# A change to a kernel

A Trainium2 kernel in raw Bass. Each change is traced through the code before it is run; then its result is given, and at the end why.

## The inputs

From the reference program:

~~~python
kernel_name = 'mk_gnn_ffn_d1_gnn_r16_f12fc8'
~~~

The reference program's inputs, by name, type and shape:

~~~text
x: float32 [6250, 256]
src: int32 [106250]
dst: int32 [106250]
edge_attr_4: float32 [106250, 4]
L0_gnn_mlp_w: float32 [5, 512, 256]
L0_gnn_mlp_b: float32 [5, 256]
L0_gnn_ew1: float32 [5, 1, 128]
L0_gnn_ew2: float32 [5, 3, 128]
L0_gnn_bn_g: float32 [5, 256]
L0_gnn_bn_b: float32 [5, 256]
L0_ffn_Wr: float32 [256, 8]
L0_ffn_W1s: float32 [256, 1024]
L0_ffn_b1s: float32 [1024]
L0_ffn_W2s: float32 [1024, 256]
L0_ffn_b2s: float32 [256]
L0_ffn_W1p: float32 [8, 256, 1024]
L0_ffn_b1p: float32 [8, 1024]
L0_ffn_W2p: float32 [8, 1024, 256]
L0_ffn_b2p: float32 [8, 256]
~~~

## The kernel

This version passes the check below. Parts that the changes do not touch are left out, as marked.

~~~python
from contextlib import ExitStack
import concourse.bass as bass
from concourse import mybir
F32 = mybir.dt.float32
BF16 = mybir.dt.bfloat16
I32 = mybir.dt.int32
ALU = mybir.AluOpType
ACT = mybir.ActivationFunctionType
AX_X = mybir.AxisListType.X
ds = bass.ds
P = 128
K = 4
GG = 4
R = 4
# ... lines 15 to 20 left out
def build(nc, x, src, dst, attr, mlp_w, mlp_b, ew1, ew2, bn_g, bn_b,
          wr, w1s, b1s, w2s, b2s, w1p, b1p, w2p, b2p, out):
    N, D = x.shape
    E = src.shape[0]
    L = mlp_w.shape[0]
    X = wr.shape[1]
    F = w1s.shape[1]
    A = attr.shape[1]
    KD = D // P
# ... lines 30 to 35 left out
    COLS = CB * P
# ... lines 37 to 42 left out
    TB = 2
# ... lines 44 to 62 left out
    with ExitStack() as ctx:
        def sb(name, shape, dt=F32):
            return ctx.enter_context(nc.sbuf_tensor(name, shape, dt))
        def sem(name):
            return ctx.enter_context(nc.semaphore(name))
        bank = ctx.enter_context(nc.psum_tensor("bank", [P, 8, 512], F32))
# ... lines 69 to 71 left out
        iota_row = sb("iota_row", [P, P])
# ... lines 73 to 83 left out
        iota_bf = arena[:, (2 + A) * COLS:(2 + A) * COLS + P // 2].bitcast(BF16)
# ... lines 85 to 91 left out
        high_parts = resid[:, :, :].rearrange("p t d -> p (t d)").bitcast(BF16).rearrange("p (t d) -> p t d", d=2 * D)
# ... lines 93 to 136 left out
        RADIX = NT + 1
# ... lines 138 to 266 left out
        class Norm:
# ... lines 268 to 279 left out
            def turn(self, pe, t, s):
                pe.wait_ge(self.ready, t + 1)
                pe.wait_ge(self.placed, t + 1)
                for k in range(KD):
                    mm = pe.transpose(bank[:, self.banks[s], k * P:(k + 1) * P],
                                      self.rows[:, s, k * P:(k + 1) * P], ident[:])
                mm.then_inc(self.turned, 1)
# ... lines 287 to 291 left out
        def tile_pairs(engine, body, rest=0):
# ... lines 293 to 309 left out
        with nc.Block() as block:
# ... lines 311 to 328 left out
            def _(pool):
                pool.memset(ident[:], 0.0).then_inc(pre_p, 1)
                pool.wait_ge(pre_p, 1)
                pool.affine_select(out=ident[:], in_=ident[:], compare_op=ALU.not_equal, fill=1.0, base=0,
                                   pattern=[[-1, P]], channel_multiplier=1).then_inc(consts, 1)
                imp = dict(allow_small_or_imprecise_dtypes=True)
                pool.iota(iota_row[:], [[1, P]], 0, 0, **imp).then_inc(consts, 1)
                pool.iota(iota_bf, [[1, P]], 0, 0, **imp).then_inc(consts, 1)
# ... lines 337 to 359 left out
            def _(dve):
                n = [0]
                def link(ins):
                    n[0] += 1
                    ins.then_inc(prep_v, 1)
# ... lines 365 to 376 left out
                dve.tensor_tensor(act_lo, c_lo.unsqueeze(1).to_broadcast([P, NT, CB]),
                                  tile_at_end.unsqueeze(2).to_broadcast([P, NT, CB]), ALU.is_lt)
                link(dve.tensor_tensor(act_hi, c_hi.unsqueeze(1).to_broadcast([P, NT, CB]),
                                       tile_at.unsqueeze(2).to_broadcast([P, NT, CB]), ALU.is_ge))
                link(dve.tensor_tensor(act_lo, act_lo, act_hi, ALU.mult))
                link(dve.tensor_tensor(act_hi, act_lo, chunk_up.unsqueeze(1).to_broadcast([P, NT, CB]), ALU.mult))
                link(dve.tensor_tensor(act_lo, act_lo, chunk_down.unsqueeze(1).to_broadcast([P, NT, CB]),
# ... lines 384 to 402 left out
                link(dve.tensor_tensor(fits[:], triples(last_c, 2), starts, ALU.subtract))
# ... lines 404 to 411 left out
                link(dve.tensor_tensor(off_w, dst_w, triples(neg_base[:], 2).unsqueeze(2).to_broadcast([P, NTR, LOOK]),
# ... lines 413 to 417 left out
                link(dve.scalar_tensor_tensor(cell, cell, trash[:], valid, ALU.subtract, ALU.mult))
                link(dve.tensor_scalar(cell, cell, trash[:], None, ALU.add))
                link(dve.tensor_tensor(clash, cell[:, :, here], cell[:, :, 2 * WIN:3 * WIN], ALU.is_equal))
                link(dve.tensor_tensor(same, dst_w[:, :, here], dst_w[:, :, 3 * WIN:4 * WIN], ALU.is_equal))
# ... lines 422 to 427 left out
                for j in range(1, WIN):
                    last = dve.tensor_tensor(equal_of(j).rearrange("p i (d j) -> p i d j", j=j),
                                             cell[:, :, :].rearrange("p i (d j) -> p i d j", j=WIN)[:, :, :, 0:j],
                                             cell[:, :, WIN + j:WIN + j + 1].unsqueeze(3).to_broadcast([P, NTR, LAGS, j]),
                                             ALU.is_equal)
                link(last)
                dve.memset(same[:, :, 0], 0.0)
                for j in range(1, WIN):
                    last = dve.tensor_reduce(same[:, :, j], equal_of(j), AX_X, ALU.add)
                link(last)
# ... lines 438 to 441 left out
                link(dve.scalar_tensor_tensor(same, cell[:, :, here], trash[:],
                                              light[:].unsqueeze(2).to_broadcast([P, NTR, WIN]), ALU.subtract, ALU.mult))
# ... lines 444 to 448 left out
                for t in range(NT):
                    last = dve.bn_aggr(ln_mv[:, t, :], ln_stats[:, t, :])
                link(last)
# ... lines 452 to 459 left out
                def count(t, s):
                    for h in range(2):
                        dve.wait_ge(counted, 2 * t + h + 1)
                        dve.tensor_tensor(hot_lo[h], iota_bf.unsqueeze(1).to_broadcast([P, CG, P]),
                                          lo_b[:, ds(t * (2 * CG) + h * CG, CG)].unsqueeze(2).to_broadcast([P, CG, P]),
                                          ALU.is_equal).then_inc(hot_ready, 1)
                    dve.tensor_tensor(hot_hi[:, :, 0:NT], iota_bf[:, 0:NT].unsqueeze(1).to_broadcast([P, CG, NT]),
                                      hi_b[:, ds(t * (2 * CG) + CG, CG)].unsqueeze(2).to_broadcast([P, CG, NT]),
                                      ALU.is_equal).then_inc(hot_ready, 1)
# ... lines 469 to 473 left out
                link(dve.tensor_tensor(deg1, deg_steps[:, 0:NT], deg_steps[:, 1:RADIX], ALU.subtract))
# ... lines 475 to 483 left out
            def _(act):
# ... lines 485 to 496 left out
                def count(t, s):
# ... lines 498 to 501 left out
                    for c in range(CG):
                        last = act.activation(step_hi[:, c, 0:RADIX], iota_row[:, 0:RADIX], ACT.Sign,
                                              bias=hi_half[:, ds(t * (2 * CG) + c, 1)], scale=-1.0)
                    last.then_inc(step_ready, 1)
# ... lines 506 to 509 left out
            def _(pe):
# ... lines 511 to 522 left out
                def count(t, s):
                    if not isinstance(t, int) or t < NT:
                        first_norm.turn(pe, t, s)
                    for h in range(2):
# ... lines 527 to 529 left out
                        for c in range(CG):
                            mm = pe.matmul(bank[:, 4, 0:RADIX] if h == 0 else bank[:, 7, 0:NT], hot_lo[h][:, c, :],
                                           step_hi[:, c, 0:RADIX] if h == 0 else hot_hi[:, c, 0:NT],
                                           start=False, stop=False)
                        mm.then_inc(counted, 1)
# ... lines 535 to 565 left out
        with nc.Block() as block:
            @block.sync
            def _(sp):
# ... lines 569 to 572 left out
                with nc.allow_non_contiguous_dma(reason="one word a row"):
                    sp.dma_start(rows0[:, HW // 2:W0 // 2].rearrange("(t p) a -> p t a", p=P),
                                 dinv[:].bitcast(I32).unsqueeze(2)).then_inc(row0_stored, 16)
# ... lines 576 to 587 left out
            def _(dve):
                def link(ins):
                    plan_links[0] += 1
                    ins.then_inc(plan_v, 1)
                    dve.wait_ge(plan_v, plan_links[0])
                def whole(i):
# ... lines 594 to 596 left out
                    for u in range(min(4, NT - i * 4)):
                        t = i * 4 + u
                        last = dve.tensor_scalar(row0_f[:, i % 2, u, :], resid[:, t, :], row0_scale[:, t:t + 1],
                                                 row0_shift[:, t:t + 1], ALU.mult, ALU.add)
                    last.then_inc(row0_v, 1)
                def rest(i):
# ... lines 603 to 605 left out
                    dve.tensor_tensor(row0_f[:, i % 2, 0:nt, :], row0_f[:, i % 2, 0:nt, :],
                                      high_parts[:, i * 4:i * 4 + nt, 0:D], ALU.subtract).then_inc(row0_rest, 1)
                def low(i):
                    nt = min(4, NT - i * 4)
                    dve.wait_ge(row0_mid, i + 1)
                    dve.tensor_tensor(low_parts[:, i * 4:i * 4 + nt, :], row0_f[:, i % 2, 0:nt, :],
                                      high_parts[:, i * 4:i * 4 + nt, D:2 * D], ALU.subtract).then_inc(row0_lo, 1)
# ... lines 613 to 625 left out
                def groups(into, last, first):
                    w = into.shape[1]
                    link(dve.scalar_tensor_tensor(span[:, 0:w], last, float(K), first, ALU.add, ALU.subtract))
# ... lines 629 to 633 left out
                def chosen(into, base, flag):
                    link(dve.tensor_scalar(into, base, -float(FAR), None, ALU.add))
# ... lines 636 to 647 left out
                link(dve.tensor_tensor(base_m[:], triples(neg_base[:], 2), triples(neg_base[:], 1), ALU.subtract))
# ... lines 649 to 651 left out
                link(dve.tensor_tensor(n_2, n_2, light[:], ALU.subtract))
# ... lines 653 to 655 left out
                link(dve.tensor_tensor(start_3, start_3, triples(first_z, 2), ALU.subtract))
# ... lines 657 to 671 left out
                link(dve.tensor_tensor(total[:, 3:4], total[:, 2:3], total[:, 1:2], ALU.subtract))
# ... lines 673 to 676 left out
            def _(act):
                def high(i):
                    nt = min(4, NT - i * 4)
                    act.wait_ge(row0_v, i + 1)
                    act.activation(high_parts[:, i * 4:i * 4 + nt, 0:D], row0_f[:, i % 2, 0:nt, :], ACT.Copy)\
                        .then_inc(row0_hi, 1)
                def middle(i):
                    nt = min(4, NT - i * 4)
                    act.wait_ge(row0_rest, i + 1)
                    act.activation(high_parts[:, i * 4:i * 4 + nt, D:2 * D], row0_f[:, i % 2, 0:nt, :], ACT.Copy)\
# ... lines 687 to 699 left out
                    turn_edges(pe, i)
        room = [0]
        def graph(n):
            room[0] += n
            assert room[0] <= 3 * SET + 1024
            return sets[:, room[0] - n:room[0]]
        GW = W0 + AP3 + 2
        assert NT * D // 2 == graph(NT * D // 2).shape[1]
        GOT0 = R * K * GW // 2
        GOT = R * K * HW // 2
        ring = graph(max(GOT, GOT0))
        got0 = ring[:, 0:GOT0].bitcast(BF16).rearrange("p (j d) -> p j d", d=GW)
        got0_words = ring[:, 0:GOT0].bitcast(I32).rearrange("p (j d) -> p j d", d=GW // 2)
        got = ring[:, 0:GOT].bitcast(BF16).rearrange("p (j d) -> p j d", d=HW)
        row_rest = ring[:, 0:4 * 2 * D].rearrange("p (s t d) -> p s t d", s=4, t=2)
        hot_room = row_out[:, :, :, :].rearrange("p a b d -> p (a b d)").bitcast(BF16)
        got_flat = ring[:, 0:GOT].bitcast(BF16)
        got0_flat = ring[:, 0:GOT0].bitcast(BF16)
        hot_flat, hot_2_flat = (hot_room[:, n * R * K * P:(n + 1) * R * K * P] for n in range(2))
        hot, hot_2 = (hot_room[:, n * R * K * P:(n + 1) * R * K * P].rearrange("p (j n) -> p j n", n=P) for n in range(2))
        dense_in_sb = arena[:, 2 * COLS:2 * COLS + NT * P // 2].bitcast(BF16)
        assert NT * P // 2 <= A * COLS
# ... lines 722 to 727 stand in the diff
        attr_got = graph(R * K * A).rearrange("p (j a) -> p j a", a=A)
        index = sb("index", [P, R * K], I32)
        summed = sb("summed", [P, D + AP3])
        edge_sum = sb("edge_sum", [P, NT, AP3])
        MIX_AT = (2 + A) * COLS + P // 2
        summed_t = arena[:, MIX_AT:MIX_AT + KD * 3 * P].rearrange("p (k n) -> p k n", k=KD)
        assert MIX_AT + KD * 3 * P <= arena.shape[1]
        bn_rec = graph(KD * (NTR + 1) * 6).rearrange("p (k t s) -> p k t s", k=KD, s=6)
        bn_mv = sb("bn_mv", [P, KD, 2])
        bn_var = sb("bn_var", [P, KD])
        bn_std = sb("bn_std", [P, KD])
        bn_inv = sb("bn_inv", [P, KD])
        bn_scale = sb("bn_scale", [P, KD])
        bn_prod = sb("bn_prod", [P, KD])
        bn_shift = sb("bn_shift", [P, KD])
        BT = 4
        NB = NT // BT + 1
        NPAIR = NT // 2 + 1
        WA = D + AP3
        working = [NT * D // 2]
        def work(n):
# ... lines 749 to 761 left out
        edge_off = by_tile(work(EW))
        edge_lo = work(EW // 2).bitcast(BF16)
        edge_hi = by_tile(work(EW // 2).bitcast(BF16))
        edge_at = by_tile(work(EW // 2).bitcast(BF16))
        spread = work(2 * LG * P // 2).bitcast(BF16).rearrange("p (s n) -> p s n", s=2)
        picked_e = work(WIN * NT).rearrange("p (j h) -> p j h", h=NT)
        edge_hi_i = by_tile(work(EW).bitcast(I32))
        scale_e = work(WIN)
        attr_e = work(2 * WIN * A).rearrange("p (s j a) -> p s j a", s=2, a=A)
        attr_p = work(WIN * AP3 // 2).bitcast(BF16).rearrange("p (j a) -> p j a", a=AP3)
        dinv_p = work((PARTS * NT + 1) // 2).bitcast(BF16)[:, 0:PARTS * NT].rearrange("p (n t) -> p n t", n=PARTS)
        dinv_r = work(NT)
        ident_b = work(P // 2).bitcast(BF16)
        lane = work(1)
        edge_hot = hot_room[:, 0:WIN * P].rearrange("p (j n) -> p j n", n=P)
        hi_hot = hot_room[:, WIN * P:WIN * (P + NT)].rearrange("p (j h) -> p j h", h=NT)
        def look_bank(i, h):
            return bank[:, (2, 6)[i % 2] + h, 0:HALF_W * NT]
        layer_in = sem("layer_in")
        mix_ready = sem("mix_ready")
        mix_made = sem("mix_made")
        index_ready = sem("index_ready")
        gathered = [sem(f"gathered{r}") for r in range(R)]
        landed = sem("landed")
        hot_in = sem("hot_in")
        attr_v = sem("attr_v")
        dense_early = sem("dense_early")
        dense_late = sem("dense_late")
        dense_used = sem("dense_used")
        take_v = sem("take_v")
        x_back = [sem(f"x_back{i}") for i in range(2)]
        pad_zero = sem("pad_zero")
        group_done = sem("group_done")
        rows_hi = sem("rows_hi")
        rows_mid = sem("rows_mid")
        rows_lo = sem("rows_lo")
        sum_done = sem("sum_done")
        sum_taken = sem("sum_taken")
        sum_turned = sem("sum_turned")
        sum_placed = sem("sum_placed")
        mixed = sem("mixed")
        mixed_taken = sem("mixed_taken")
        attr_in_ring = sem("attr_in_ring")
        edge_win = sem("edge_win")
        edge_set = sem("edge_set")
        spread_in = sem("spread_in")
        spread_taken = sem("spread_taken")
        spread_far = sem("spread_far")
        spread_used = sem("spread_used")
        picked_v = sem("picked_v")
# ... lines 812 to 843 left out
        with nc.Block() as block:
            @block.sync
            def _(sp):
# ... lines 847 to 857 left out
                def layer(l, first, final):
                    with placed(sp, mybir.EngineType.SP, 0, steps_h, 0):
                        now = sp.snap(quad, min_val=0, max_val=MAX_ALL)
                        for r in range(R):
                            sp.wait_ge(gathered[r], now * (16 * K) + 16 * K)
                            if not first:
# ... lines 864 to 879 left out
                    for i in range(NB - 1):
# ... lines 881 to 884 left out
                        sp.dma_start(to[:, :, 0:2 * D], high_parts[:, i * BT:i * BT + nt, :]).then_inc(rows_stored[i % 4], 16)
# ... lines 886 to 894 left out
                for rows_of, count in fill:
                    for a in range(0, count, FILL):
                        u = min(FILL, count - a) // P
                        sp.dma_start(rows_of[a:a + u * P, :].rearrange("(p u) d -> p u d", u=u),
                                     zero[:].bitcast(F32).unsqueeze(1).to_broadcast([P, u, D])).then_inc(slots_zero, 16)
# ... lines 900 to 903 left out
            def _(pool):
# ... lines 905 to 908 left out
                def layer(l, first, final):
                    if not first:
# ... lines 911 to 913 left out
                    with placed(pool, mybir.EngineType.Pool, 0, steps_h, 0):
                        now = pool.snap(quad, min_val=0, max_val=MAX_ALL)
                        for r in range(R):
                            pool.wait_ge(index_ready, now * R + (r + 1))
                            gated(pool)
                            if not first:
                                pool.wait_ge(group_done, now * R + (r + 1))
                                gated(pool)
                            for j in range(r * K, r * K + K):
                                pool.indirect_dma_start(
                                    got0_words[:, j, 0:W0 // 2] if first else got[:, j, :], None, rows0 if first else rows,
# ... lines 925 to 930 left out
                    for p in range(NPAIR):
# ... lines 932 to 934 left out
                        pool.tensor_copy(high_parts[:, p * 2:p * 2 + w, D:2 * D], row_rest[:, p % 4, 0:w, :])\
# ... lines 936 to 938 left out
            def _(act):
                g = counter(act, "act_group")
                col = counter(act, "act_column")
                def indices(first):
                    now = act.snap(g, min_val=0, max_val=MAX_ALL)
                    c = act.snap(col, min_val=0, max_val=COLS - K)
                    act.wait_ge(group_done if first else landed, now + 1)
                    gated(act)
                    act.activation(index[:, ds(now % R * K, K)], src_col[:, ds(c, K)], ACT.Copy).then_inc(index_ready, 1)
                    if first:
# ... lines 949 to 954 left out
                def layer(l, first, final):
                    def relu_h(t, n):
                        act.wait_ge(mixed, l * NT + t + n + 1)
                        gated(act)
                        for k in range(KD):
                            last = act.activation(feat_t[:, k, nodes(t, n)], bank[:, MIX[k], 0:n * P], ACT.Relu,
                                                  bias=layer_b[:, ds(l, 1), k])
                        last.then_inc(mixed_taken, n)
                    def keep_mix():
                        act.wait_ge(mix_ready, l + 1)
                        act.activation(edge_mix[0:AP3, :], bank[0:AP3, 4, 0:D], ACT.Copy).then_inc(mix_made, 1)
# ... lines 966 to 969 left out
                    def load_late(i):
                        if isinstance(i, int) and i == 0 and not first:
# ... lines 972 to 982 left out
                    def triple(i, head):
                        n = start_h(i, 0)
                        with act.Fori(0, n):
                            indices(first)
# ... lines 987 to 989 left out
                        indices(first)
                        n = start_h(i, 2)
                        with act.Fori(0, n):
                            indices(first)
                        indices(first)
                        n = start_h(i, 4)
                        with act.Fori(0, n):
                            indices(first)
# ... lines 998 to 1000 left out
                    def partly_dense():
                        triple(0, True)
                        with placed(act, mybir.EngineType.Activation, 1, NTR, 0) as i:
                            triple(i, False)
                        n = start_h(NTR, 0)
                        with act.Fori(0, n):
                            indices(first)
                        indices(first)
                        relu_h(NT - 4, 3)
                        relu_h(NT - 1, 1)
                    partly_dense()
                    act.wait_ge(var_ready, l + 1)
                    act.activation(bn_std[:], bn_var[:], ACT.Sqrt).then_inc(std_ready, 1)
                    act.wait_ge(coeffs, l + 1)
                    def apply(i):
                        nt = min(BT, NT - i * BT)
                        for k in range(KD):
                            span = feat_t[:, k, i * BT * P:(i * BT + nt) * P]
                            last = act.activation(span, span, ACT.Identity if final else ACT.Relu,
                                                  bias=bn_shift[:, k:k + 1], scale=bn_scale[:, k:k + 1])
                        last.then_inc(applied, 1)
                    def high(p):
                        w = min(2, NT - p * 2)
                        act.wait_ge(row_turned, l * NPAIR + p + 1)
# ... lines 1025 to 1031 stand in the diff
                        for i in range(NB):
                            apply(i)
                        return
                    apply(0)
                    apply(1)
                    for p in range(NPAIR):
                        high(p)
                        if p % 2 == 0 and p // 2 + 2 < NB:
                            apply(p // 2 + 2)
                for i in range(NTR):
                    at = act.value_load(starts_i[0:1, i:i + 1], min_val=0, max_val=WIN_MAX * P)
                    for flat, into in ((dst, edge_dst), (src, edge_src)):
                        act.dma_start(into[:, i, :], flat[ds(at, P * WIN)].rearrange("(p j) -> p j", p=P))\
                            .then_inc(edge_win, 16)
                for n in range(NTR * NL):
                    act.wait_ge(spread_in, n + 1)
                    if n >= 2:
                        act.wait_ge(spread_used, n - 1)
                    act.activation(spread[:, n % 2, :], bank[:, n % 2, :], ACT.Abs, bias=lane).then_inc(spread_far, 1)
                    act.wait_ge(spread_far, n + 1)
                    act.activation(spread[:, n % 2, :], spread[:, n % 2, :], ACT.Relu, bias=1.0, scale=-1.0)\
                        .then_inc(spread_taken, 1)
# ... lines 1054 to 1064 left out
            def _(dve):
                g = counter(dve, "dve_group")
                col = counter(dve, "dve_column")
                n_a = counter(dve, "dve_open")
                n_b = counter(dve, "dve_light")
                CHAIN = 4
                def layer(l, first, final):
                    def place(t, r=0):
                        q = l * NT + t
                        dve.wait_ge(sum_turned, q + 2)
                        dve.wait_ge(mixed, q - r + 1)
                        dve.tensor_copy(summed_t[:, :, r * P:(r + 1) * P], bank[:, 2, 0:D].rearrange("p (k n) -> p k n", k=KD))
                        dve.tensor_copy(edge_sum_t[0:AP3, r * P:(r + 1) * P], bank[0:AP3, 2, D:D + P]).then_inc(sum_placed, 1)
                    def stats_h(i, n, w):
                        dve.wait_ge(mixed_taken, l * NT + i * 3 + w + 1)
                        for k in range(KD):
                            last = dve.bn_stats(bn_rec[:, k, ds(i, 1), :].rearrange("p a s -> p (a s)"),
                                                feat_t[:, k, ds(i * 3 * P, n)])
                        return last
                    def ones(base, base_2=None):
                        now = dve.snap(g, min_val=0, max_val=MAX_ALL)
                        c = dve.snap(col, min_val=0, max_val=COLS - K)
                        at = now % R * K
# ... lines 1088 to 1098 stand in the diff
                            dve.wait_ge(attr_in_ring, now * 16 + 32)
                            gated(dve)
                            here = got0[:, ds(at, K), :]
                            def attr_part(n):
                                return here[:, :, W0 + n * A:W0 + n * A + A]
                            def made(n):
                                dve.wait_ge(attr_v, now * 4 + n)
                                gated(dve)
                            def scaled(to):
                                return dve.tensor_tensor(to, attr_got[:, ds(at, K), :],
                                                         here[:, :, HW:W0].bitcast(F32).to_broadcast([P, K, A]), ALU.mult)
                            scaled(attr_rest[:, 0, :, :]).then_inc(attr_v, 1)
                            scaled(attr_part(0)).then_inc(attr_v, 1)
                            made(2)
                            for to in (attr_rest[:, 1, :, :], attr_part(1)):
                                dve.tensor_tensor(to, attr_rest[:, 0, :, :], attr_part(0), ALU.subtract).then_inc(attr_v, 1)
                            made(4)
                            ins = dve.tensor_tensor(attr_part(2), attr_rest[:, 1, :, :], attr_part(1), ALU.subtract)
                        ins.then_inc(hot_in, 1)
                        dve.reg_add(g, g, 1)
                        dve.reg_add(col, col, K)
                    def start_h(i, what):
# ... lines 1121 to 1123 left out
                    def take(t, b):
# ... lines 1125 to 1128 left out
                        if first:
# ... lines 1130 to 1156 left out
                        with dve.Fori(0, dve.snap(n_b, min_val=2, max_val=MAXG + 1)):
                            ones(neg_base[:, ds(i * 3 + 1, 1)])
                        take(i * 3, 0)
                        place(i * 3)
                        n = start_h(i, 4)
                        with dve.Fori(0, n):
                            ones(base_m[:, ds(i, 1)])
                        if not head:
                            stats_h(i - 1, 3 * P, 3)
                        open_tile(i + 1)
                        take(i * 3 + 1, 1)
                        place(i * 3 + 1, 1)
                    def partly_dense():
                        open_tile(0)
                        triple(0, True)
                        with placed(dve, mybir.EngineType.DVE, 1, NTR, 0) as i:
                            triple(i, False)
                        take(NT - 2, 5)
                        place(NT - 2, 2)
                        with dve.Fori(0, dve.snap(n_a, min_val=2, max_val=MAXG)):
                            ones(neg_base[:, NT - 1:NT])
                        stats_h(NTR - 1, 3 * P, 3)
                        take(NT - 1, 0)
                        place(NT - 1)
                    partly_dense()
                    links = [0]
                    def link(ins):
                        links[0] += 1
                        ins.then_inc(stats_v, 1)
                        dve.wait_ge(stats_v, l * CHAIN + links[0])
                    link(stats_h(NTR, LAST, 1))
                    gated(dve)
                    for k in range(KD):
                        last = dve.bn_aggr(bn_mv[:, k, :], bn_rec[:, k, :, :].rearrange("p t s -> p (t s)"))
                    link(last)
                    dve.tensor_scalar(bn_var[:], bn_mv[:, :, 1], EPS, None, ALU.add).then_inc(var_ready, 1)
                    dve.wait_ge(std_ready, l + 1)
                    link(dve.reciprocal(bn_inv[:], bn_std[:]))
                    link(dve.tensor_tensor(bn_scale[:], bn_inv[:], tile(layer_g, l), ALU.mult))
                    assert links[0] == CHAIN
                    dve.tensor_tensor(bn_prod[:], bn_mv[:, :, 0], bn_scale[:], ALU.mult).then_inc(coeffs2, 1)
                    dve.wait_ge(coeffs2, l + 1)
                    dve.tensor_tensor(bn_shift[:], tile(layer_s, l), bn_prod[:], ALU.subtract).then_inc(coeffs, 1)
# ... lines 1200 to 1206 stand in the diff
                        gated(dve)
                        dve.wait_ge(rows_hi, l * NPAIR + p + 1)
                        gated(dve)
                        here = turned_pair(p, w)
                        for u in range(w):
                            t = p * 2 + u
                            last = dve.scalar_tensor_tensor(row_rest[:, p % 4, u, :], here[:, u, :], dinv[:, t:t + 1],
                                                            high_parts[:, t, 0:D], ALU.mult, ALU.subtract)
                        last.then_inc(row_taken, 1)
                    def low(p):
                        w = min(2, NT - p * 2)
                        dve.wait_ge(rows_mid, l * NPAIR + p + 1)
                        gated(dve)
                        dve.tensor_tensor(low_parts[:, p * 2:p * 2 + w, :], row_rest[:, p % 4, 0:w, :],
                                          high_parts[:, p * 2:p * 2 + w, D:2 * D], ALU.subtract).then_inc(rows_lo, 1)
                    def add_final(p):
                        w = min(2, NT - p * 2)
                        if p * 2 + w > HALF:
                            dve.wait_ge(x_back[1], 32)
                        else:
                            dve.wait_ge(x_back[0], 16)
                        here = resid[:, p * 2:p * 2 + w, :]
# ... lines 1229 to 1247 left out
                def chain(ins):
                    m[0] += 1
                    ins.then_inc(plan_v, 1)
                    dve.wait_ge(plan_v, m[0])
                def over(ap, n, w):
                    return ap.unsqueeze(n).to_broadcast(w)
                chain(dve.tensor_copy(dinv_p[:, 0, :], dinv[:]))
                chain(dve.tensor_tensor(dinv_r, dinv[:], dinv_p[:, 0, :], ALU.subtract))
                chain(dve.tensor_copy(dinv_p[:, 1, :], dinv_r))
                dve.tensor_tensor(dinv_p[:, 2, :], dinv_r, dinv_p[:, 1, :], ALU.subtract)
# ... lines 1258 to 1261 left out
                chain(dve.tensor_tensor(edge_off, edge_dst, over(triples(neg_base[:], 2), 2, [P, NTR, WIN]), ALU.add))
                chain(dve.tensor_scalar(edge_src, edge_src, P - 1, None, ALU.bitwise_and))
                chain(dve.tensor_copy(edge_lo, edge_src.rearrange("p i j -> p (i j)")))
                dve.sem_inc(edge_set, 1)
                dve.tensor_copy(edge_hi, edge_hi_i)
                chain(dve.tensor_scalar(edge_off, edge_off, -1.0, float(P), ALU.max, ALU.min))
                chain(dve.scalar_tensor_tensor(edge_off, edge_off, 1.0, over(light[:], 2, [P, NTR, WIN]), ALU.add, ALU.mult))
                chain(dve.tensor_scalar(edge_at, edge_off, -1.0, None, ALU.add))
                def pick(i):
                    chain(dve.tensor_tensor(hi_hot, over(iota_bf[:, 0:NT], 1, [P, WIN, NT]),
                                            over(edge_hi[:, i, :], 2, [P, WIN, NT]), ALU.is_equal))
                    dve.wait_ge(spread_used, (i + 1) * NL)
                    for h in range(2):
                        part = slice(h * HALF_W, (h + 1) * HALF_W)
                        dve.tensor_tensor(picked_e[:, part, :], look_bank(i, h).rearrange("p (j h) -> p j h", h=NT),
                                          hi_hot[:, part, :], ALU.mult).then_inc(picked_v, 1)
                    dve.wait_ge(picked_v, 2 * i + 2)
                    chain(dve.tensor_reduce(scale_e, picked_e, AX_X, ALU.add))
                    chain(dve.tensor_tensor(attr_e[:, 0, :, :], edge_attr[:, i, :, :], over(scale_e, 2, [P, WIN, A]), ALU.mult))
                    if i:
                        dve.wait_ge(edge_summed, i)
                    chain(dve.tensor_copy(attr_p[:, :, 0:A], attr_e[:, 0, :, :]))
                    chain(dve.tensor_tensor(attr_e[:, 1, :, :], attr_e[:, 0, :, :], attr_p[:, :, 0:A], ALU.subtract))
                    chain(dve.tensor_copy(attr_p[:, :, A:2 * A], attr_e[:, 1, :, :]))
                    dve.tensor_tensor(attr_p[:, :, 2 * A:AP3], attr_e[:, 1, :, :], attr_p[:, :, A:2 * A], ALU.subtract)
                    dve.tensor_tensor(edge_hot, over(iota_bf, 1, [P, WIN, P]), over(edge_at[:, i, :], 2, [P, WIN, P]),
                                      ALU.is_equal).then_inc(edge_parts_in, 1)
                for i in range(NTR):
                    pick(i)
                dve.wait_ge(edge_summed, NTR + 1)
# ... lines 1292 to 1297 stand in the diff
                in_layers(dve, layer)
            @block.tensor
            def _(pe):
                turns_h = pe.alloc_register("pe_turns")
                hot_at = pe.alloc_register("pe_hot_at")
                got_at = pe.alloc_register("pe_got_at")
                slot = pe.alloc_register("pe_slot")
                pe.reg_mov(turns_h, 1)
                pe.reg_mov(hot_at, 0)
                pe.reg_mov(got_at, 0)
                pe.reg_mov(slot, 0)
                def layer(l, first, final):
                    def zeroed(b):
                        pe.matmul(bank[:, b, 0:2 * D], zero[:, 0:P], zero[:, 0:2 * D], start=True, stop=False)
                    def group(b, edges, shared=False):
                        pe.wait_ge(hot_in if first else landed, pe.snap(turns_h, min_val=1, max_val=MAX_ALL + R + 1))
                        gated(pe)
                        at = pe.snap(hot_at, min_val=0, max_val=(R - 1) * K * P)
                        from_here = pe.snap(got_at, min_val=0, max_val=(R - 1) * K * (GW if first else HW))
                        rows_here, wide = (got0_flat, GW) if first else (got_flat, HW)
                        def add(b, edges, ones, j, start, stop):
                            to = tile(bank, b)
                            pe.matmul(to, ones, rows_here[:, ds(from_here + j * wide, 2 * D)], start=start, stop=False)
                            mm = pe.matmul(to[:, D:2 * D], ones, rows_here[:, ds(from_here + (j * wide + 2 * D), D)],
                                           start=False, stop=stop)
                            if first:
                                mm = pe.matmul(edges, ones, rows_here[:, ds(from_here + (j * wide + W0), AP3)], start=False,
                                               stop=stop)
                            return mm
                        for j in range(K):
                            mm = add(b, edges, hot_flat[:, ds(at + j * P, P)], j, False, shared and j == K - 1)
                            if shared:
                                if j == K - 1:
                                    mm.then_inc(sum_done, 1)
                                mm = add(1, bank[:, 4, 0:AP3], hot_2_flat[:, ds(at + j * P, P)], j, j == 0, False)
                        mm.then_inc(group_done, 1)
                        pe.reg_add(turns_h, turns_h, 1)
                        if first:
# ... lines 1336 to 1343 left out
                    def edges_zero(e, w):
                        if first:
                            pe.matmul(bank[:, e, 0:w], zero[:, 0:P], zero[:, 0:w], start=True, stop=False)
                    def edges_closed(e, w):
                        if first:
# ... lines 1349 to 1352 left out
                    def dense_sums(i, part, more=()):
# ... lines 1354 to 1359 left out
                        for u in range(DENSE_PARTS[part], DENSE_PARTS[part + 1]):
                            if u in more:
                                more[u]()
                            pe.matmul(bank[:, 5, 0:2 * D], dense_in_sb[:, u * P:(u + 1) * P], high_parts[:, u, :],
                                      start=u == 0, stop=False)
                            mm = pe.matmul(bank[:, 5, D:2 * D], dense_in_sb[:, u * P:(u + 1) * P], low_parts[:, u, :],
                                           start=False, stop=u == NT - 1)
                            if u == EARLY - 1:
                                mm.then_inc(dense_used, 1)
                            if u == NT - 1:
                                mm.then_inc(sum_done, 1)
# ... lines 1371 to 1377 left out
                    def mix_h(t, n, f):
# ... lines 1379 to 1389 left out
                        mm = pe.matmul(o, edge_mix[:, c], edge_sum_t[:, 0:n * P], start=False, stop=True)
                        if f == KD - 1:
                            mm.then_inc(mixed, n)
                    pe.wait_ge(layer_in, (l + 1) * (16 + 32 * PARTS))
                    if not first:
                        pe.wait_ge(applied, l * NB)
                    pe.wait_ge(row_taken, l * NPAIR + 4)
                    for k in range(KD):
                        mm = pe.matmul(bank[0:AP3, 4, 0:D], edge_w[:, k, :, :].rearrange("p n a -> p (n a)"), mix_w[:, KD + k, :],
                                       start=k == 0, stop=k == KD - 1)
                    mm.then_inc(mix_ready, 1)
# ... lines 1401 to 1405 left out
                    def triple(i, head):
# ... lines 1407 to 1417 left out
                        pe.wait_ge(sum_taken, l * NT + i * 3 + (2 if first else 1))
# ... lines 1419 to 1433 left out
                        edges = bank[:, 4, ds(pe.value_load(plan_h[:, ds(i + 7 * NU, 1)], min_val=0, max_val=AP3), AP3)]\
                            if first else None
# ... lines 1436 to 1444 left out
                        pe.wait_ge(sum_taken, l * NT + NTR * 3)
                        gated(pe)
                        zeroed(0)
                        edges_zero(7, AP3)
                        n = steps_of(NTR, 0)
                        group(0, bank[:, 7, 0:AP3])
                        turn(NT - 2)
                        mix_h(NT - 4, 3, 0)
                        mix_h(NT - 4, 3, 1)
                        with pe.Fori(0, n):
                            group(0, bank[:, 7, 0:AP3])
                        edges_closed(7, AP3)
                        closed(0)
                    partly_dense()
                    if first:
                        pe.reg_add(turns_h, turns_h, R)
                    turn(NT - 1)
                    for f in range(KD):
                        mix_h(NT - 1, 1, f)
                    for i in range(NB):
                        pe.wait_ge(applied, l * NB + i + 1)
                        for t in range(i * BT, min(i * BT + BT, NT), 2):
# ... lines 1467 to 1473 stand in the diff
                    if n >= 2:
                        pe.wait_ge(spread_taken, n - 1)
                    for u in range(LG):
                        mm = pe.matmul(bank[:, n % 2, u * P:(u + 1) * P],
                                       edge_lo[:, n * LG + u:n * LG + u + 1].to_broadcast([P, P]), ident_b,
                                       start=True, stop=True)
                    mm.then_inc(spread_in, 1)
                def look_up(n):
                    i = n // NL
                    if n % NL == 0:
                        if i >= 2:
                            pe.wait_ge(picked_v, 2 * i - 2)
                        for h in range(2):
                            pe.matmul(look_bank(i, h), zero[:, 0:P], zero[:, 0:HALF_W * NT], start=True, stop=False)
                    pe.wait_ge(spread_taken, n + 1)
                    for u in range(LG):
                        j = n % NL * LG + u
                        to = look_bank(i, j // HALF_W)[:, j % HALF_W * NT:(j % HALF_W + 1) * NT]
                        for part in range(PARTS):
                            mm = pe.matmul(to, spread[:, n % 2, u * P:(u + 1) * P], dinv_p[:, part, :], start=False,
                                           stop=j % HALF_W == HALF_W - 1 and part == PARTS - 1)
                    mm.then_inc(spread_used, 1)
                def sum_edges(i):
                    pe.wait_ge(edge_parts_in, i + 1)
                    for j in range(WIN):
                        mm = pe.matmul(bank[:, 5, i * AP3:(i + 1) * AP3], edge_hot[:, j, :], attr_p[:, j, :], start=False,
                                       stop=i == NTR - 1 and j == WIN - 1)
                    mm.then_inc(edge_summed, 1 if i < NTR - 1 else 2)
# ... lines 1502 to 1541 left out
        with nc.Block() as block:
# ... lines 1543 to 1554 left out
            def _(dve):
                dve.wait_ge(stats2_v, NT)
                for t in range(NT):
                    last = dve.bn_aggr(ln_mv[:, t, :], ln_stats[:, t, :])
                last.then_inc(stats2_v, 1)
# ... lines 1560 to 1591 left out
            def _(pe):
# ... lines 1593 to 1598 left out
                def logits(i):
# ... lines 1600 to 1603 left out
                    for k in range(KD):
                        mm = pe.matmul(bank[0:X, 3 + i % 2, 0:nt * P], route_w[:, k, :],
                                       feat_t[:, k, i * 4 * P:(i * 4 + nt) * P], start=k == 0, stop=k == KD - 1)
                    mm.then_inc(logits_ready, 1)
                def turn_logits(i):
                    pe.wait_ge(logits_taken, i + 1)
                    for t in range(i * 4, min(i * 4 + 4, NT)):
                        mm = pe.transpose(bank[:, 7, t * X:(t + 1) * X], logits_t[:, t * P:(t + 1) * P],
                                          ident[0:X, 0:X])
                    return mm
# ... lines 1614 to 1623 left out
                for i in range(done - 1, NT // 4 + 1):
                    mm = turn_logits(i)
                mm.then_inc(logits_done, 1)
# ... lines 1627 to 1629 left out
        def over_experts(v):
            return v.unsqueeze(2).to_broadcast([P, NT, X])
# ... lines 1632 to 1641 left out
        before = room(P // 2).bitcast(BF16)
# ... lines 1643 to 1645 left out
        class Expert:
# ... lines 1647 to 1651 left out
            def tensor(self, pe, at, s, rows_in, nt, between=None):
                w1, w2 = w1_set(s), w2_set(s)
                def up(c):
                    pe.wait_ge(self.hidden_ready, at * KF + c + 1)
                    for k in range(KD):
                        mm = pe.matmul(bank[:, c % 4, 0:nt * P], w1[:, k, c * P:(c + 1) * P], rows_in(k),
                                       start=k == 0, stop=k == KD - 1)
                    mm.then_inc(self.up_done, 1)
                def down(c):
# ... lines 1661 to 1663 left out
                    for u in range(nt):
                        mm = pe.matmul(bank[:, 4 + u, 0:D], hidden[:, c, u * P:(u + 1) * P], w2[:, c, :],
                                       start=c == 0, stop=c == KF - 1)
                    mm.then_inc(self.down_done, 1)
# ... lines 1668 to 1690 left out
        def take_shared(dve, b, nt):
            dve.wait_ge(shared.down_done, b * KF + 2 * KF)
            for u in range(nt):
                last = dve.tensor_tensor(tile(resid, b * TB + u), bank[:, 4 + u, 0:D],
                                         tile(resid, b * TB + u), ALU.add)
            last.then_inc(shared.sums_taken, 1)
# ... lines 1697 to 1702 left out
        with nc.Block() as block:
            @block.gpsimd
            def _(pool):
# ... lines 1706 to 1710 left out
                pool.affine_select(out=before, in_=ones_b, compare_op=ALU.is_gt, fill=0.0, base=0,
                                   pattern=[[1, P]], channel_multiplier=-1).then_inc(route_c, 1)
            @block.scalar
            def _(act):
# ... lines 1715 to 1719 left out
                act.activation(first_sums, bank[:, 4:4 + TB, 0:D], ACT.Copy).then_inc(shared.sums_taken, 1)
# ... lines 1721 to 1731 left out
            def _(dve):
                n = [0]
                def link(ins):
                    n[0] += 1
                    ins.then_inc(route_v, 1)
# ... lines 1737 to 1741 left out
                dve.tensor_tensor(prob2, logit, over_experts(most), ALU.subtract).then_inc(shifted, 1)
# ... lines 1743 to 1747 left out
                def pick(probs, top, into):
                    link(dve.tensor_reduce(top, probs, AX_X, ALU.max))
                    link(dve.tensor_tensor(score, probs, over_experts(top), ALU.is_equal))
                    link(dve.tensor_tensor(score, score, order.unsqueeze(1).to_broadcast([P, NT, X]), ALU.mult))
                    link(dve.tensor_reduce(most, score, AX_X, ALU.max))
                    link(dve.tensor_tensor(into, score, over_experts(most), ALU.is_equal))
# ... lines 1754 to 1769 left out
                for e in range(X):
                    last = dve.tensor_tensor_scan(until[:, :, e], top1, score[:, :, e], 0.0, ALU.mult, ALU.add)
                link(last)
                link(dve.tensor_tensor(place_all, until, score, ALU.subtract))
# ... lines 1774 to 1780 left out
                link(dve.tensor_tensor(counts_up, blocks_f, counts, ALU.subtract))
                link(dve.tensor_scalar(region, counts_up, float(TOK), None, ALU.mult))
                link(dve.tensor_tensor(place_all, place_all, region.unsqueeze(1).to_broadcast([P, NT, X]), ALU.add))
# ... lines 1784 to 1806 left out
        with nc.Block() as block:
# ... lines 1808 to 1833 left out
            def _(dve):
                def prepare(t, u, seen):
                    wait_past(dve, sent[u], seen)
                    dve.tensor_scalar(send[:, u, :], tile(resid, t), ln_mv[:, ds(t, 1), 0], ln_rstd[:, ds(t, 1)],
                                      ALU.subtract, ALU.mult)
# ... lines 1839 to 1867 left out
        def experts(engine, name, body, before=None, after=None):
# ... lines 1869 to 1882 left out
        with nc.Block() as block:
# ... lines 1884 to 1921 left out
            def _(dve):
# ... lines 1923 to 1926 left out
                def body(e, s, at):
# ... lines 1928 to 1930 left out
                    for u in range(TB):
                        last = dve.tensor_tensor(block_out[:, u, :], bank[:, 4 + u, 0:D], tile(bias2, e), ALU.add)
                    last.then_inc(routed.sums_taken, 1)
# ... lines 1934 to 1938 left out
            def _(pe):
                def turn(at):
                    pe.wait_ge(rows_in, at * 16 + 16)
                    pe.wait_ge(rows_placed, at + 1)
                    for k in range(KD):
                        for u in range(TB):
                            mm = pe.transpose(bank[:, 6, (k * TB + u) * P:(k * TB + u + 1) * P],
                                              block_in[:, u, k * P:(k + 1) * P], ident[:])
                    mm.then_inc(rows_turned, 1)
# ... lines 1948 to 2051 left out
~~~

## The check

Each version is built for the chip and then run in the instruction-level simulator with its race detector on. The run must end, and the outputs must be finite and agree with the reference within bounds. A version can fail by a data race, a semaphore race, a deadlock, NaN or inf, wrong values, a read of memory that it has not written, or a refusal by the build. The simulator fills memory that was never written with NaN and refuses most reads of bytes that still belong to an earlier tile.

## Change 1, to the kernel above

~~~diff
--- before.py
+++ after.py
@@ -722,6 +722,7 @@
         DENSE_PARTS = (0, 12, 24, 34, NT)
         EARLY = DENSE_PARTS[1]
         MIX = (3, 6)
+        ROW_BANKS = (4, 5, 6, 3)
         def dense_cells(i, a, b):
             return dense[ds(i * ROOM, CELLS), :].rearrange("(p f) a -> p (f a)", p=P)[:, a * P:b * P]
         attr_rest = graph(2 * K * A).rearrange("p (s j a) -> p s j a", s=2, a=A)
@@ -1025,7 +1026,7 @@
                         gated(act)
                         for u in range(w):
                             t = p * 2 + u
-                            last = act.activation(high_parts[:, t, 0:D], bank[:, 4 + p % 4, u * D:(u + 1) * D], ACT.Copy,
+                            last = act.activation(high_parts[:, t, 0:D], bank[:, ROW_BANKS[p % 4], u * D:(u + 1) * D], ACT.Copy,
                                                   scale=dinv[:, t:t + 1])
                         last.then_inc(rows_hi, 1)
                     if final:
@@ -1088,11 +1089,11 @@
                         dve.wait_ge(group_done, now + 1)
                         gated(dve)
                         dst_here = dst_col[:, ds(c, K)].unsqueeze(2).to_broadcast([P, K, P])
-                        lanes = iota_bf.unsqueeze(1).to_broadcast([P, K, P])
-                        ins = dve.scalar_tensor_tensor(hot[:, ds(at, K), :], dst_here, base, lanes, ALU.add, ALU.is_equal)
+                        lanes = bank[:, 7, 512 - P:512].unsqueeze(1).to_broadcast([P, K, P])
+                        ins = dve.scalar_tensor_tensor(hot[:, ds(at, K), :], lanes, base, dst_here, ALU.subtract, ALU.is_equal)
                         if base_2 is not None:
-                            ins = dve.scalar_tensor_tensor(hot_2[:, ds(at, K), :], dst_here, base_2, lanes,
-                                                           ALU.add, ALU.is_equal)
+                            ins = dve.scalar_tensor_tensor(hot_2[:, ds(at, K), :], lanes, base_2, dst_here,
+                                                           ALU.subtract, ALU.is_equal)
                         if first:
                             dve.wait_ge(landed, now + (R + 1))
                             gated(dve)
@@ -1200,7 +1201,7 @@
                     def turned_pair(p, w):
                         dve.wait_ge(row_turned, l * NPAIR + p + 1)
                         gated(dve)
-                        return bank[:, 4 + p % 4, 0:w * D].rearrange("p (t d) -> p t d", t=w)
+                        return bank[:, ROW_BANKS[p % 4], 0:w * D].rearrange("p (t d) -> p t d", t=w)
                     def rest(p):
                         w = min(2, NT - p * 2)
                         dve.wait_ge(rows_lo, l * NPAIR + p + 1)
@@ -1292,6 +1293,7 @@
                 dve.tensor_tensor(edge_sum[:, 2:3 * NTR:3, :],
                                   bank[:, 5, 0:NTR * AP3].rearrange("p (i a) -> p i a", a=AP3),
                                   over(triples(dinv[:], 2), 2, [P, NTR, AP3]), ALU.mult).then_inc(edge_parts_in, 1)
+                chain(dve.tensor_copy(bank[:, 7, 512 - P:512], iota_row[:]))
                 dve.sem_inc(row_taken, 4)
                 dve.sem_inc(rows_lo, 4)
                 dve.sem_inc(sum_placed, 1)
@@ -1467,7 +1469,7 @@
                             pe.wait_ge(row_taken, l * NPAIR + t // 2 + 1)
                             for u in range(min(2, NT - t)):
                                 for k in range(KD):
-                                    mm = pe.transpose(bank[:, 4 + t // 2 % 4, ds(u * D + k * P, P)],
+                                    mm = pe.transpose(bank[:, ROW_BANKS[t // 2 % 4], ds(u * D + k * P, P)],
                                                       feat_t[:, k, (t + u) * P:(t + u + 1) * P], ident[:])
                             mm.then_inc(row_turned, 1)
                 def spread_out(n):
~~~

### Trace

1. The hunks in order.
- Hunk 1 adds `ROW_BANKS = (4, 5, 6, 3)`.
- Hunk 2: `high(p)` on ScalarE reads bank `ROW_BANKS[p % 4]` in place of `4 + p % 4`.
- Hunk 3: `ones` takes `lanes` from `bank[:, 7, 384:512]` (fp32, PSUM) in place of `iota_bf` (bf16, SBUF). It swaps the operand order and uses subtract.
- Hunk 4: `turned_pair` reads `ROW_BANKS[p % 4]`.
- Hunk 5: VectorE copies `iota_row` into `bank[:, 7, 384:512]` through `chain` (`plan_v`), before the `sem_inc` lines.
- Hunk 6: the row transposes write `ROW_BANKS[t // 2 % 4]`.

2. Hunks 2, 4, 6: do writer and readers agree? With p = t // 2, pairs 0, 1, 2, 3, 4 use banks 4, 5, 6, 3, 4 on all three sides. Only pairs with p % 4 == 3 move, from bank 7 to bank 3. Reuse is held by `pe.wait_ge(row_taken, l * NPAIR + t // 2 + 1)`. With the 4 initial counts, this waits for `rest(p - 4)`, which itself waits on `rows_hi`. The ring still has four distinct banks.

3. Is bank 3 free when pair 3 is transposed? Bank 3 is `MIX[0]`, read by `relu_h` on ScalarE. The transposes wait on `pe.wait_ge(applied, l * NB + i + 1)`. `apply` follows `act.wait_ge(coeffs, l + 1)`. `coeffs` follows `stats_h(NTR, LAST, 1)`, which waits on `mixed_taken` for the last `relu_h`. The last read of bank 3 is therefore complete before any row transpose.

4. Is bank 3 free when the next layer mixes into it? The layer opens with `pe.wait_ge(row_taken, l * NPAIR + 4)`. After 4 initial counts and NPAIR increments per layer, this is every `rest` of the previous layer. All reads of row banks are complete before the first `mix_h`. After the final layer the block ends before the logits use `3 + i % 2`. The move to bank 3 closes.

5. Hunk 3, the arithmetic. Before: `dst + base == lane`. After: `lane - base == dst`. These are equal for exact integers in fp32. With base = -128·t and t = 2, lane 5 gives 5 + 256 = 261, which matches dst 261, as 261 - 256 = 5 did. A base offset by `FAR` still matches no destination, provided the values stay below 2^24; the value of `FAR` is left out.

6. Hunk 3, legality. The instruction has one tensor input in PSUM (`lanes`), one in SBUF (`dst_here`), a pointer scalar in SBUF, and a bf16 output in SBUF. The Trainium skill, "PSUM — Partial Sum Buffer", allows a VectorE instruction at most one tensor input from PSUM, and requires 4-byte writes. Hunk 5 writes fp32 and `lanes` is the only PSUM input. Column 384 is byte 1536, aligned, and the run ends at byte 2048, inside the bank.

7. Hunk 5, who writes the bytes first? `iota_row` is written by `pool.iota(iota_row[:], ...)` in the first block, which has ended. The copy is wrapped in `chain`, which increments `plan_v` and waits for it, so the later reads in `ones` on the same engine see it. The extra link raises `m[0]` and the semaphore together. Any later waiter on `plan_v` is not printed. Bank 7 in this block before the layers: `look_bank` uses (2, 6)[i % 2] + h, so for odd i and h = 1 it is bank 7, columns `0:HALF_W * NT`. The copy stands after `dve.wait_ge(edge_summed, NTR + 1)`, and each `pick(i)` waited on `spread_used` for its look-up matmuls and read its banks. TensorE is done with bank 7 by then, so overwriting columns 384 to 511 loses nothing.

8. Does the iota survive the layers? After the change the row transposes no longer touch bank 7. The remaining printed writers are `edges_zero(7, AP3)`, `group(0, bank[:, 7, 0:AP3])` and `edges_closed(7, AP3)`. They write columns 0 to AP3 - 1, which is three parts of A, far below 384 on the printed layout. `start=True` in `edges_zero` clears written-bits, not data, so the iota values remain readable.

9. Do those writers run while VectorE reads bank 7? All are gated by `first`: `edges_zero` has `if first:`, and `add` issues `pe.matmul(edges, ones, ..., W0), AP3)` only `if first`. In layer 0, at the tail of `partly_dense`, TensorE runs `edges_zero(7, AP3)`, one `group(0, bank[:, 7, 0:AP3])`, then `n` more in `pe.Fori(0, n)`. VectorE feeds the `n` groups of that loop from `with dve.Fori(0, dve.snap(n_a, min_val=2, max_val=MAXG)): ones(neg_base[:, NT - 1:NT])`, so at least two calls of `ones` belong to this tile.

10. What orders `ones` for group g + 1 against the matmuls of group g? `ones` waits on `dve.wait_ge(group_done, now + 1)` before reading `lanes`. The ring has R = 4 slots (`at = now % R * K`). `ones(0)` needs `group_done >= 1` before any group has run, so the semaphore carries an initial count, set in lines left out. With any initial count c ≥ 1, `ones(now)` waits only for `now + 1 - c` finished groups.
- For c = 4, the ring depth, `ones(g + 1)` waits for group g - 3, not for group g.
- For c = 1, it waits for group g, and the ring would be useless. The pool's wait `now * R + (r + 1)` over r in 0..3 and the `turns_h` jump by R point to a depth of R.

11. Run the tail with groups G, G + 1. VectorE finishes `ones(G)` and increments `hot_in`. TensorE passes `pe.wait_ge(hot_in ...)` and issues K = 4 rounds, each with a matmul into bank 7, columns 0 to AP3 - 1, on all 128 partitions. VectorE goes straight to `ones(G + 1)`, whose wait was met by group G - 3, and reads bank 7, columns 384 to 511, on all 128 partitions. No semaphore lies between the two. `edges_zero(7, AP3)` is another TensorE write to bank 7, behind a wait on `sum_taken`.

12. Disjoint columns do not help. The Trainium skill, "PSUM — Partial Sum Buffer", states that two engines on the same bank and quadrant collide even at different addresses, and that guarding must be by bank. A TensorE write and a VectorE read of bank 7 are unordered. Before the change `ones` read only SBUF, so this pair did not exist. Whether `triple` also uses bank 7 for edges is left out. Such a use could only make the conflict earlier. The evacuation of bank 7 in `take` under `if first:` is also left out.

13. Weighing. The build should accept the operands (step 6), the values are unchanged (step 5), every new read has a prior write (step 7), and bank 3 is closed by `applied` and `row_taken`. The semaphore counts are unchanged apart from one self-contained link. The one open fault is the unordered pair on bank 7 in layer 0, present by the structure of the ring on every run that reaches the last tile. The `group` overlap of step 11 rests on an initial `group_done` above 1. The forecast is a PSUM bank conflict, reported as a data race.

Verdict before the run: it fails with a data race (chance of passing: 36 in 100).

### Result

The version failed with a data race.

~~~text
PsumBankConflict: PSUM bank conflict (core 0): DVE READ(bank) and the earlier PE WRITE(bank) both use PSUM bank 7, partitions 0-31, and nothing orders them: the earlier instruction is PE instruction #2614 and engine DVE is only synchronized with PE instructions through #2610.
Prior Instruction I-12936 :  PE Matmult out=[dt.float32@bank_set+3584:[[4096, 128], [1, 12]]] in=[dt.bfloat16@zero_set:[[512, 128], [1, 12]], dt.bfloat16@zero_set:[[512, 128], [1, 128]]] start_tensor_calc=True stop_tensor_calc=False tile_size=(128, 128) tile_position=(0, 0) 
Current Instruction I-7198 : DVE TensorScalarPtr out=[dt.bfloat16@row_out_set:R[DVE_tmp_7196][[4096, 128], [1, 512]]] in=[dt.float32@bank_set+3968:[[4096, 128], [0, 4], [1, 128]], dt.float32@neg_base_set:[[49, 128], [1, 1]], dt.float32@arena_set:R[DVE_tmp_7203][[6400, 128], [1, 4], [0, 128]]] op0=AluOpType.subtract reverse0=False op1=AluOpType.is_equal reverse1=False apply_transpose=False is_tensor_scalar_addr=False is_scalar_tensor_tensor=True is_tensor_tensor_scan=False negate_second_output=False 
~~~

## Trying a fix

Step 11 found it. PE #2614 is `edges_zero(7, AP3)`: offset 3584 opens bank 7, 12 columns are AP3. The DVE instruction I-7198 is `ones` reading `lanes` at 3968, column 384. DVE is ordered only through #2610. Layer 0 needs lanes outside bank 7.

~~~diff
--- before.py
+++ after.py
@@ -1090,5 +1090,5 @@
                         gated(dve)
                         dst_here = dst_col[:, ds(c, K)].unsqueeze(2).to_broadcast([P, K, P])
-                        lanes = bank[:, 7, 512 - P:512].unsqueeze(1).to_broadcast([P, K, P])
+                        lanes = (iota_bf if first else bank[:, 7, 512 - P:512]).unsqueeze(1).to_broadcast([P, K, P])
                         ins = dve.scalar_tensor_tensor(hot[:, ds(at, K), :], lanes, base, dst_here, ALU.subtract, ALU.is_equal)
                         if base_2 is not None:
@@ -1181,4 +1181,6 @@
                         place(NT - 1)
                     partly_dense()
+                    if first:
+                        dve.tensor_copy(bank[:, 7, 512 - P:512], iota_row[:])
                     links = [0]
                     def link(ins):
@@ -1294,5 +1296,4 @@
                                   bank[:, 5, 0:NTR * AP3].rearrange("p (i a) -> p i a", a=AP3),
                                   over(triples(dinv[:], 2), 2, [P, NTR, AP3]), ALU.mult).then_inc(edge_parts_in, 1)
-                chain(dve.tensor_copy(bank[:, 7, 512 - P:512], iota_row[:]))
                 dve.sem_inc(row_taken, 4)
                 dve.sem_inc(rows_lo, 4)
~~~

Every printed layer use of bank 7 by TensorE is under `first`, where `ones` now reads SBUF. The copy follows `place(NT - 1)`, whose `sum_turned` wait covers the tail, and precedes `link(stats_h(NTR, LAST, 1))`, whose wait covers its completion. `CHAIN` stays 4. Later layers keep the PSUM lanes. The risk is a left-out use of bank 7 or of `iota_row`, or a bank 3 fault hidden so far; both look unlikely. Chance of passing: 80 in 100.

The patched version passed the check.

The run confirms that layer 0's bank 7 conflict is gone and no other fault shows; the patched version was not run on a chip. The patch cures the fault: in layer 0 `lanes` is `iota_bf` in SBUF. It gives up the PSUM lanes there and keeps them in later layers. That `place(NT - 1)` covers the tail rests on the left-out `turn` and the initial count of `sum_turned`. No run tested the moved copy alone.

## Why change 1 failed

The deciding rule is in the Trainium skill, "PSUM — Partial Sum Buffer": two engines on one bank and quadrant must be ordered even at disjoint columns. The original kernel had the same matmul, but `ones` read `iota_bf` in SBUF.

By that page, an overlap on a chip raises `PSUM_COLLISION` and can corrupt the read (not run).

The trace in hindsight. The forecast was right. Steps 9, 11 and 12 decided it: TensorE writes bank 7 under `first`, and no semaphore puts the reads in `ones` in order with that write.

Step 11 named `edges_zero` as one writer but ran the last tile. The message likely shows tile 0, since its `neg_base` operand has no offset. That answers the doubt in step 12: an unprinted earlier use of bank 7 likely exists.

Step 10 inferred the initial `group_done` from left-out lines; the message does not give it. The `group` overlap of step 11 was not reported, and the patched version lacks it. That version keeps `ROW_BANKS`, so steps 2 to 4 hold in the simulator.

To carry over. When a change moves a constant operand from SBUF into spare columns of a PSUM bank, list every access to that bank by TensorE and ScalarE during the phases that read it, including those under `if first:`. Each one in the same quadrants needs an order against the reads, whatever the columns.
